# A first full kernel for a normalised-adjacency GNN layer followed by a GCN and selective-scan (Mamba) layer, written with explicit semaphores on all five engines

A Trainium2 kernel in raw Bass, reviewed for correctness before it was run.

## The reference

~~~python
import numpy as np
import jax
import jax.numpy as jnp
def _softmax(x, axis=-1):
    return jax.nn.softmax(x, axis=axis)
def _gelu(x):
    return jax.nn.gelu(x, approximate=True)
def _silu(x):
    return jax.nn.silu(x)
def _sigmoid(x):
    return jax.nn.sigmoid(x)
def _layernorm(x, axis=-1, eps=1e-05):
    m = jnp.mean(x, axis=axis, keepdims=True)
    v = jnp.var(x, axis=axis, keepdims=True)
    return (x - m) / jnp.sqrt(v + eps)
def _scatter_add(tgt, idx, src, axis=0):
    return tgt.at[idx].add(src)
def _segment_sum(src, seg, n):
    return jax.ops.segment_sum(src, seg, n)
kernel_name = 'mk_adj_preln_d2_adj_r2_7ee320'
def setup_inputs(seed: int=0):
    np.random.seed(seed)
    _w = jnp.asarray
    def _rec_inputs():
        import jax
        import jax.numpy as jnp
        _gk = jax.random.key(seed)
        x = -0.0005207 + 1.001 * jax.random.normal(jax.random.fold_in(_gk, 1), (8192, 128), jnp.float32)
        _a = jax.random.bernoulli(jax.random.fold_in(_gk, 2), 0.00195312, (8192, 8192))
        _a = jnp.logical_or(_a, jnp.swapaxes(_a, -1, -2))
        _a = jnp.logical_or(_a, jnp.eye(8192, dtype=bool))
        _af = _a.astype(jnp.float32)
        _af = _af * jax.random.uniform(jax.random.fold_in(_gk, 3), (8192, 8192), jnp.float32, 0.05, 1)
        adj = _af
        return (x, adj)
    x, adj = _rec_inputs()
    def _L0_gnn_setup():
        import jax, jax.numpy as jnp
        import numpy as np
        N = 4096
        F_IN = 128
        F_OUT = 128
        key = jax.random.key(seed)
        k1, k2, k3, k4 = jax.random.split(key, 4)
        x = jax.random.normal(k1, (N, F_IN), dtype=jnp.float32)
        adj = jax.random.uniform(k2, (N, N), dtype=jnp.float32)
        bound = 1.0 / np.sqrt(F_IN)
        W = jax.random.uniform(k3, (F_OUT, F_IN), dtype=jnp.float32, minval=-bound, maxval=bound)
        b = jax.random.uniform(k4, (F_OUT,), dtype=jnp.float32, minval=-bound, maxval=bound)
        return {'x': x, 'adj': adj, 'W': W, 'b': b}
    _L0_gnn_all = _L0_gnn_setup()
    _L0_gnn_in = {k: v for k, v in _L0_gnn_all.items() if k in ('W', 'b')}
    del _L0_gnn_all
    def _L1_gnn_setup():
        import jax, jax.numpy as jnp
        import numpy as np
        from jax import lax
        D_MODEL = 128
        D_STATE = 16
        D_CONV = 4
        EXPAND = 2
        D_INNER = EXPAND * D_MODEL
        DT_RANK = (D_MODEL + 15) // 16
        N = 2048
        EPS = 1e-05
        def _mamba(h, w_in, conv_w, conv_b, w_xp, w_dt, b_dt, A_log, D_skip, w_out):
            L = h.shape[0]
            xz = h @ w_in
            xc, z = (xz[:, :D_INNER], xz[:, D_INNER:])
            xpad = jnp.pad(xc, ((D_CONV - 1, 0), (0, 0)))
            xconv = sum((xpad[k:k + L] * conv_w[:, k] for k in range(D_CONV))) + conv_b
            u = jax.nn.silu(xconv)
            dbc = u @ w_xp
            dt = jax.nn.softplus(dbc[:, :DT_RANK] @ w_dt + b_dt)
            B = dbc[:, DT_RANK:DT_RANK + D_STATE]
            C = dbc[:, DT_RANK + D_STATE:]
            A = -jnp.exp(A_log)
            dA = jnp.exp(dt[:, :, None] * A[None])
            dBu = dt[:, :, None] * B[:, None, :] * u[:, :, None]
            def step(hst, inp):
                dAt, dBut, Ct = inp
                hst = dAt * hst + dBut
                return (hst, hst @ Ct)
            _, ys = lax.scan(step, jnp.zeros((D_INNER, D_STATE), h.dtype), (dA, dBu, C))
            y = ys + u * D_skip
            y = y * jax.nn.silu(z)
            return y @ w_out
        key = jax.random.key(seed)
        ks = jax.random.split(key, 16)
        x = jax.random.normal(ks[0], (N, D_MODEL), dtype=jnp.float32)
        a = jax.random.uniform(ks[1], (N, N), dtype=jnp.float32)
        adj = a / a.sum(axis=1, keepdims=True)
        s = lambda fi, fo: 1.0 / np.sqrt(fi)
        gcn_w = jax.random.uniform(ks[2], (D_MODEL, D_MODEL), jnp.float32, -s(D_MODEL, 0), s(D_MODEL, 0))
        gcn_b = jnp.zeros((D_MODEL,), jnp.float32)
        ln_g = jnp.ones((D_MODEL,), jnp.float32)
        ln_b = jnp.zeros((D_MODEL,), jnp.float32)
        w_in = jax.random.normal(ks[3], (D_MODEL, 2 * D_INNER), jnp.float32) * s(D_MODEL, 0)
        conv_w = jax.random.normal(ks[4], (D_INNER, D_CONV), jnp.float32) * s(D_CONV, 0)
        conv_b = jnp.zeros((D_INNER,), jnp.float32)
        w_xp = jax.random.normal(ks[5], (D_INNER, DT_RANK + 2 * D_STATE), jnp.float32) * s(D_INNER, 0)
        w_dt = jax.random.normal(ks[6], (DT_RANK, D_INNER), jnp.float32) * s(DT_RANK, 0)
        b_dt = jnp.log(jnp.expm1(jnp.exp(jax.random.uniform(ks[7], (D_INNER,), jnp.float32, np.log(0.001), np.log(0.1)))))
        A_log = jnp.log(jnp.broadcast_to(jnp.arange(1, D_STATE + 1, dtype=jnp.float32), (D_INNER, D_STATE)))
        D_skip = jnp.ones((D_INNER,), jnp.float32)
        w_out = jax.random.normal(ks[8], (D_INNER, D_MODEL), jnp.float32) * s(D_INNER, 0)
        return dict(x=x, adj=adj, gcn_w=gcn_w, gcn_b=gcn_b, ln_g=ln_g, ln_b=ln_b, w_in=w_in, conv_w=conv_w, conv_b=conv_b, w_xp=w_xp, w_dt=w_dt, b_dt=b_dt, A_log=A_log, D_skip=D_skip, w_out=w_out)
    _L1_gnn_all = _L1_gnn_setup()
    _L1_gnn_in = {k: v for k, v in _L1_gnn_all.items() if k in ('gcn_w', 'gcn_b', 'ln_g', 'ln_b', 'w_in', 'conv_w', 'conv_b', 'w_xp', 'w_dt', 'b_dt', 'A_log', 'D_skip', 'w_out')}
    del _L1_gnn_all
    return {'x': x, 'adj': adj, 'L0_gnn_W': _L0_gnn_in['W'], 'L0_gnn_b': _L0_gnn_in['b'], 'L1_gnn_gcn_w': _L1_gnn_in['gcn_w'], 'L1_gnn_gcn_b': _L1_gnn_in['gcn_b'], 'L1_gnn_ln_g': _L1_gnn_in['ln_g'], 'L1_gnn_ln_b': _L1_gnn_in['ln_b'], 'L1_gnn_w_in': _L1_gnn_in['w_in'], 'L1_gnn_conv_w': _L1_gnn_in['conv_w'], 'L1_gnn_conv_b': _L1_gnn_in['conv_b'], 'L1_gnn_w_xp': _L1_gnn_in['w_xp'], 'L1_gnn_w_dt': _L1_gnn_in['w_dt'], 'L1_gnn_b_dt': _L1_gnn_in['b_dt'], 'L1_gnn_A_log': _L1_gnn_in['A_log'], 'L1_gnn_D_skip': _L1_gnn_in['D_skip'], 'L1_gnn_w_out': _L1_gnn_in['w_out']}
def reference(x, adj, L0_gnn_W, L0_gnn_b, L1_gnn_gcn_w, L1_gnn_gcn_b, L1_gnn_ln_g, L1_gnn_ln_b, L1_gnn_w_in, L1_gnn_conv_w, L1_gnn_conv_b, L1_gnn_w_xp, L1_gnn_w_dt, L1_gnn_b_dt, L1_gnn_A_log, L1_gnn_D_skip, L1_gnn_w_out):
    import jax
    import jax.numpy as jnp
    def _L0_gnn_ref(x, adj, W, b):
        import jax, jax.numpy as jnp
        import numpy as np
        N = 4096
        F_IN = 128
        F_OUT = 128
        D = jnp.sum(adj, axis=1)
        d_inv_sqrt = jnp.power(D + 1e-09, -0.5)
        adj_norm = adj * d_inv_sqrt[:, None] * d_inv_sqrt[None, :]
        h = adj_norm @ x
        out = h @ W.T + b
        return jax.nn.relu(out)
    def _L1_gnn_ref(x, adj, gcn_w, gcn_b, ln_g, ln_b, w_in, conv_w, conv_b, w_xp, w_dt, b_dt, A_log, D_skip, w_out):
        import jax, jax.numpy as jnp
        import numpy as np
        from jax import lax
        D_MODEL = 128
        D_STATE = 16
        D_CONV = 4
        EXPAND = 2
        D_INNER = EXPAND * D_MODEL
        DT_RANK = (D_MODEL + 15) // 16
        N = 2048
        EPS = 1e-05
        def _mamba(h, w_in, conv_w, conv_b, w_xp, w_dt, b_dt, A_log, D_skip, w_out):
            L = h.shape[0]
            xz = h @ w_in
            xc, z = (xz[:, :D_INNER], xz[:, D_INNER:])
            xpad = jnp.pad(xc, ((D_CONV - 1, 0), (0, 0)))
            xconv = sum((xpad[k:k + L] * conv_w[:, k] for k in range(D_CONV))) + conv_b
            u = jax.nn.silu(xconv)
            dbc = u @ w_xp
            dt = jax.nn.softplus(dbc[:, :DT_RANK] @ w_dt + b_dt)
            B = dbc[:, DT_RANK:DT_RANK + D_STATE]
            C = dbc[:, DT_RANK + D_STATE:]
            A = -jnp.exp(A_log)
            dA = jnp.exp(dt[:, :, None] * A[None])
            dBu = dt[:, :, None] * B[:, None, :] * u[:, :, None]
            def step(hst, inp):
                dAt, dBut, Ct = inp
                hst = dAt * hst + dBut
                return (hst, hst @ Ct)
            _, ys = lax.scan(step, jnp.zeros((D_INNER, D_STATE), h.dtype), (dA, dBu, C))
            y = ys + u * D_skip
            y = y * jax.nn.silu(z)
            return y @ w_out
        h = jax.nn.relu(adj @ x @ gcn_w + gcn_b)
        mu = h.mean(-1, keepdims=True)
        var = h.var(-1, keepdims=True)
        h = (h - mu) * lax.rsqrt(var + EPS) * ln_g + ln_b
        return _mamba(h, w_in, conv_w, conv_b, w_xp, w_dt, b_dt, A_log, D_skip, w_out)
    h = jnp.maximum(_layernorm(x, axis=-1), 0.0)
    x = x + _L0_gnn_ref(h, adj, L0_gnn_W, L0_gnn_b)
    h = jnp.maximum(_layernorm(x, axis=-1), 0.0)
    x = x + _L1_gnn_ref(h, adj, L1_gnn_gcn_w, L1_gnn_gcn_b, L1_gnn_ln_g, L1_gnn_ln_b, L1_gnn_w_in, L1_gnn_conv_w, L1_gnn_conv_b, L1_gnn_w_xp, L1_gnn_w_dt, L1_gnn_b_dt, L1_gnn_A_log, L1_gnn_D_skip, L1_gnn_w_out)
    return x
_drawn_inputs = setup_inputs
def setup_inputs(seed=0):
    import zlib
    import numpy as np
    out = dict(_drawn_inputs(seed))
    spreads = {'L1_gnn_gcn_b': (0.0, 0.356),
     'L1_gnn_ln_g': (1.0, 0.2),
     'L1_gnn_ln_b': (0.0, 0.1),
     'L1_gnn_conv_b': (0.0, 0.1),
     'L1_gnn_D_skip': (1.0, 0.2)}
    factors = {'L1_gnn_w_dt': 3.691}
    for name, (base, spread) in spreads.items():
        noise = np.random.default_rng([zlib.crc32(name.encode()), seed]).standard_normal(out[name].shape)
        drawn = base * np.exp(spread * noise) if base else spread * noise
        out[name] = jnp.asarray(drawn.astype(out[name].dtype))
    for name, factor in factors.items():
        out[name] = (out[name] * factor).astype(out[name].dtype)
    return out
~~~

## The kernel

A first version; none has passed the check yet.

The kernel streams the 8192×8192 adjacency through a four-slot ring in three passes. Pass A sums degrees and forms the lower and diagonal products of layer 0. Pass B, from the last strip up, completes layer 0 and starts layer 1's upper products, and pass C finishes layer 1. In pass C a software pipeline of 16 slots per 512-row chunk interleaves those products with the normalisation, projections, convolution, softplus and one scan per state. B and C rows are broadcast over the partitions by a matmul on a three-term bf16 split. One SBUF arena is laid out twice so that everything fits.

~~~python
from contextlib import ExitStack
import concourse.bass as bass
from concourse import mybir
P = 128
N = 8192
F = 128
DI = 256
DS = 16
RANK = 8
HALVES = DI // P
STRIP = 1024
NS = N // STRIP
TPS = STRIP // P
BJ = 512
JT = BJ // P
NB = N // BJ
BPS = STRIP // BJ
BLOCK = JT * STRIP
MM = 512
RING = 4
T = 512
NCH = N // T
CPS = STRIP // T
CT = T // P
NBC = 2 * DS
KP = 3 * NBC
KD = KP + RANK
CONV = 4
LN_EPS = 1e-5
DEG_EPS = 1e-9
HSB = 4
F32 = mybir.dt.float32
BF16 = mybir.dt.bfloat16
ALU = mybir.AluOpType
ACT = mybir.ActivationFunctionType
def pass_a_order(i):
    lower, upper = list(range(BPS * i)), list(range(BPS * (i + 1), NB))
    total, products = len(lower) + len(upper), len(lower)
    return [(lower if (n + 1) * products // total > n * products // total else upper).pop(0) for n in range(total)]
def build(nc, adj, x, w0t, b0, gcn_w, gcn_b, ln_g, ln_b, w_in, conv_w, conv_b, w_x, w_dt, b_dt, a_log, d_skip,
          w_out, ident_in, out):
    x1_dram = nc.dram_tensor("x1_scratch", (P, N // P * F), F32, kind="Internal").ap()
    upper1_dram = nc.dram_tensor("upper1_scratch", (P, N), F32, kind="Internal").ap()
    loads = [("A", i, s) for i in range(NS) for s in pass_a_order(i)]
    loads += [("B", i, s) for i in reversed(range(NS)) for s in reversed(range(BPS * (i + 1), NB))]
    loads += [("C", i, s) for i in range(NS) for s in range(BPS * (i + 1))]
    load_at = {key: q for q, key in enumerate(loads)}
    adds_at, blocks_at = {}, {}
    adds = blocks = 0
    for i in range(NS):
        for n, s in enumerate(pass_a_order(i)):
            adds += n > 0
            adds_at[load_at["A", i, s]] = adds + (n == 0)
            if s < BPS * i:
                blocks += 1
                blocks_at[load_at["A", i, s]] = blocks
        adds += BPS
    adds_per_strip = NB - 1
    assert adds == NS * adds_per_strip
    for q, (phase, _, _) in enumerate(loads):
        if phase != "A":
            blocks += 1
            blocks_at[q] = blocks
    FIRST_SLOT, LAST_SLOT = -DS, NCH * DS + 8
    products = {g: [] for g in range(FIRST_SLOT - 1, LAST_SLOT)}
    for i in range(NS):
        mms = [(i, s, a, h) for s in range(BPS * (i + 1)) for a in range(JT) for h in range(STRIP // MM)]
        if i == 0:
            products[FIRST_SLOT - 1] += mms
            continue
        start, end = DS * (CPS * i - 3) + 4, DS * (CPS * i - 1) + 2
        for n, mm in enumerate(mms):
            products[start + n * (end - start) // len(mms)].append(mm)
    misc = []
    for g in range(FIRST_SLOT, LAST_SLOT):
        k, n = divmod(g, DS)
        if n == 5 and 0 <= k - 1 < NCH:
            misc.append(("out", k - 1))
        if 0 <= k + 1 < NCH:
            misc += {3: [("gcn", k + 1)], 6: [("tr", k + 1)], 7: [("xz0", k + 1)], 8: [("xz1", k + 1)],
                     9: [("xz2", k + 1)], 10: [("xz3", k + 1)], 11: [("dbc", k + 1)],
                     12: [("dt0", k + 1), ("dt1", k + 1)]}.get(n, [])
    misc_at = {key: m for m, key in enumerate(misc)}
    with ExitStack() as ctx:
        def sb(name, shape, dt=F32):
            return ctx.enter_context(nc.sbuf_tensor(name, shape, dt))
        def sem(name):
            return ctx.enter_context(nc.semaphore(name))
        ring = sb("ring", [P, RING, BLOCK])
        diag_h1 = sb("diag_h1", [P, BPS * BLOCK])
        diag = diag_h1[:, :].rearrange("p (b c) -> p b c", b=BPS)
        h1 = diag_h1[:, 0:N]
        arena = sb("arena", [P, 3 * N])
        h0 = arena[:, 0:N]
        part = arena[:, N:2 * N]
        top = [2 * N]
        def work(cols):
            top[0] += cols
            assert top[0] <= 3 * N
            return arena[:, top[0] - cols:top[0]]
        xs = [work(STRIP) for _ in range(2)]
        after_xs = top[0]
        rowacc = work(BLOCK)
        top[0] = after_xs
        s0 = work(STRIP)
        pre = work(STRIP)
        x1 = [work(STRIP) for _ in range(2)]
        l1_stage = work(STRIP)
        top[0] = 0
        def work2(*dims):
            size = 1
            for d in dims:
                size *= d
            v = work(size)
            if len(dims) == 2:
                v = v.rearrange("p (a b) -> p a b", a=dims[0])
            return v
        s1 = work2(STRIP)
        l1_part = s1
        gbuf = work2(CT, F)
        h_t = work2(T)
        xcp = [work2(HALVES, T + CONV) for _ in range(2)]
        cv = work2(HALVES, T)
        u = [work2(HALVES, T) for _ in range(2)]
        sz = [work2(HALVES, T) for _ in range(2)]
        bcv = work2(T)
        dt = [work2(HALVES, T) for _ in range(2)]
        w = [work2(HALVES, T) for _ in range(2)]
        da = [work2(HALVES, T) for _ in range(2)]
        dbu = work2(HALVES, T)
        hs = [work2(HALVES, T) for _ in range(HSB)]
        csb = [work2(T) for _ in range(2)]
        yg = work2(HALVES, T)
        x1t = [work2(CT, F) for _ in range(2)]
        parts = [sb(f"parts{i}", [KP, T], BF16) for i in range(2)]
        ident = sb("ident", [P, P])
        pick = sb("pick", [KP, NBC], BF16)
        ones = sb("ones", [P, 1])
        w0t_sb = sb("w0t_sb", [P, F])
        b0_sb = sb("b0_sb", [P, F])
        gw_sb = sb("gw_sb", [P, F])
        gb_sb = sb("gb_sb", [P, F])
        ln_sb = sb("ln_sb", [P, 2])
        w_in_sb = sb("w_in_sb", [P, 2 * DI])
        conv_sb = sb("conv_sb", [P, HALVES, CONV])
        cols_sb = sb("cols_sb", [P, 3, HALVES])
        wx_sb = sb("wx_sb", [P, HALVES, KD])
        wdt_sb = sb("wdt_sb", [P, DI])
        a_sb = sb("a_sb", [P, HALVES, DS])
        wo_sb = sb("wo_sb", [P, HALVES, F])
        state = sb("state", [P, HALVES, DS])
        dcol = sb("dcol", [P, N // P])
        stats = sb("stats", [P, TPS, 6])
        mv = sb("mv", [P, TPS, 2])
        base = sb("base", [P, TPS])
        minus_half = sb("minus_half", [P, TPS])
        rstd = sb("rstd", [P, TPS])
        nmr = sb("nmr", [P, TPS])
        ps = ctx.enter_context(nc.psum_tensor("ps", [P, 8, MM], F32))
        acc0 = [ps[:, 0:2, :], ps[:, 2:4, :]]
        ps_deg = ps[:, 4, 0:TPS]
        acc1 = ps[:, 4:6, :]
        ps_w = ps[:, 6:8, :]
        acc_c = ps[:, 2:4, :]
        y_ps = ps[:, 0:2, :]
        b_ps = [ps[:, 4, :], ps[:, 5, :]]
        c_ps = ps[:, 6, :]
        m_ps = ps[:, 7, :]
        weights_in = sem("weights_in")
        ring_in = [sem(f"ring_in{i}") for i in range(RING)]
        diag_in = [sem(f"diag_in{i}") for i in range(BPS)]
        xs_in = [sem(f"xs_in{i}") for i in range(2)]
        consts_done = sem("consts_done")
        a_done = sem("a_done")
        dve_step = sem("dve_step")
        adds_done = sem("adds_done")
        blocks_done = sem("blocks_done")
        diag_done = sem("diag_done")
        fold_done = sem("fold_done")
        base_ready = sem("base_ready")
        pow_done = sem("pow_done")
        norm_ready = sem("norm_ready")
        normed = sem("normed")
        h0_ready = sem("h0_ready")
        part_ready = sem("part_ready")
        layer0_sum = sem("layer0_sum")
        s0_ready = sem("s0_ready")
        w_done = sem("w_done")
        x1_ready = sem("x1_ready")
        x1_out = [sem(f"x1_out{i}") for i in range(2)]
        l1_staged = sem("l1_staged")
        l1_out = sem("l1_out")
        l1_back = sem("l1_back")
        s1_ready = sem("s1_ready")
        misc_full = sem("misc_full")
        misc_free = sem("misc_free")
        act_step = sem("act_step")
        conv_done = sem("conv_done")
        u_ready = sem("u_ready")
        sz_ready = sem("sz_ready")
        parts_ready = sem("parts_ready")
        ex_ready = sem("ex_ready")
        w1_ready = sem("w1_ready")
        log_ready = sem("log_ready")
        dt_ready = sem("dt_ready")
        b_ready = sem("b_ready")
        c_ready = sem("c_ready")
        c_copied = sem("c_copied")
        da_ready = sem("da_ready")
        dbu_done = sem("dbu_done")
        scan_done = sem("scan_done")
        state_saved = sem("state_saved")
        mult_done = sem("mult_done")
        pair_done = sem("pair_done")
        nsum_done = sem("nsum_done")
        y_free = sem("y_free")
        yg_ready = sem("yg_ready")
        x1t_in = [sem(f"x1t_in{i}") for i in range(2)]
        o_ready = sem("o_ready")
        out_done = [sem(f"out_done{i}") for i in range(2)]
        NORM_C = 2 * NS
        block = ctx.enter_context(nc.Block())
        def tile_of(h, t):
            return h[:, t * F:(t + 1) * F]
        def rows(v, n):
            return v.rearrange("p (t f) -> p t f", t=n)
        def halves(v):
            return v.rearrange("p (h c) -> p h c", c=MM)
        def evacuated(eng, kind, k):
            eng.wait_ge(misc_free, misc_at[kind, k] + 1)
        weight_loads = [
            (ident[:, :], ident_in), (w0t_sb[:, :], w0t), (b0_sb[:, :], b0.to_broadcast([P, F])),
            (gw_sb[:, :], gcn_w), (gb_sb[:, :], gcn_b.to_broadcast([P, F])),
            (ln_sb[:, 0:1], ln_g), (ln_sb[:, 1:2], ln_b), (w_in_sb[:, :], w_in),
            (conv_sb[:, :, :], conv_w), (cols_sb[:, 0, :], conv_b), (cols_sb[:, 1, :], b_dt),
            (cols_sb[:, 2, :], d_skip), (a_sb[:, :, :], a_log), (wo_sb[:, :, :], w_out),
            (wdt_sb[KP:KD, :], w_dt), (wx_sb[:, :, KP:KD], w_x[:, :, 0:RANK]),
        ] + [(wx_sb[:, :, r * NBC:(r + 1) * NBC], w_x[:, :, RANK:RANK + NBC]) for r in range(3)]
        n_weights = len(weight_loads)
        @block.sync
        def _(sp):
            def load(q):
                _, i, s = loads[q]
                old = q - RING
                if old >= 0:
                    if old in adds_at:
                        sp.wait_ge(adds_done, adds_at[old])
                    if old in blocks_at:
                        sp.wait_ge(blocks_done, blocks_at[old])
                    sp.wait_ge(ring_in[q % RING], 16 * (q // RING))
                sp.dma_start(ring[:, q % RING, :], adj[s, i]).then_inc(ring_in[q % RING], 16)
            for i in range(NS):
                for s in pass_a_order(i):
                    load(load_at["A", i, s])
                for b in range(BPS):
                    if i:
                        sp.wait_ge(adds_done, adds_per_strip * i)
                        sp.wait_ge(diag_done, i)
                        sp.wait_ge(diag_in[b], 16 * i)
                    sp.dma_start(diag[:, b, :], adj[BPS * i + b, i]).then_inc(diag_in[b], 16)
            for q, (phase, _, _) in enumerate(loads):
                if phase != "A":
                    load(q)
        @block.gpsimd
        def _(pool):
            nc.gpsimd.memset(ones[:, :], 1.0).then_inc(consts_done, 1)
            nc.gpsimd.memset(minus_half[:, :], -0.5).then_inc(consts_done, 1)
            nc.gpsimd.memset(state[:, :, :], 0.0).then_inc(consts_done, 1)
            def power(m, cols):
                pool.wait_ge(base_ready, m + 1)
                if m == 0:
                    pool.wait_ge(consts_done, 3)
                else:
                    pool.wait_ge(norm_ready, m)
                nc.gpsimd.tensor_tensor(rstd[:, 0:cols], base[:, 0:cols], minus_half[:, 0:cols],
                                        ALU.pow).then_inc(pow_done, 1)
            for m in range(3 * NS):
                power(m, TPS)
            for g in range(FIRST_SLOT, LAST_SLOT):
                k, n = divmod(g, DS)
                if n == 4 and 0 <= k + 1 < NCH:
                    power(3 * NS + k + 1, CT)
                if 0 <= k < NCH:
                    buf = hs[g % HSB]
                    pool.wait_ge(scan_done, 2 * (g + 1))
                    nc.gpsimd.tensor_copy(state[:, :, n:n + 1], buf[:, :, T - 1:T]).then_inc(state_saved, 1)
                    pool.wait_ge(state_saved, g + 1)
                    pool.wait_ge(c_copied, g + 1)
                    nc.gpsimd.tensor_tensor(buf, buf, csb[g % 2].unsqueeze(1).to_broadcast([P, HALVES, T]),
                                            ALU.mult).then_inc(mult_done, 1)
                    if n % 2:
                        pool.wait_ge(mult_done, g + 1)
                        even = hs[(g - 1) % HSB]
                        nc.gpsimd.tensor_tensor(even, even, buf, ALU.add).then_inc(pair_done, 1)
        @block.vector
        def _(dve):
            steps = [0]
            def step(ins):
                steps[0] += 1
                ins.then_inc(dve_step, 1)
                dve.wait_ge(dve_step, steps[0])
            powers = [0]
            def norm_stats(tiles):
                n = len(tiles)
                for t, v in enumerate(tiles):
                    ins = nc.vector.bn_stats(stats[:, t, :], v)
                step(ins)
                for t in range(n):
                    ins = nc.vector.bn_aggr(mv[:, t, :], stats[:, t, :])
                step(ins)
                powers[0] += 1
                nc.vector.tensor_scalar(base[:, 0:n], mv[:, 0:n, 1], LN_EPS, None, ALU.add).then_inc(base_ready, 1)
            def norm_bias(n):
                dve.wait_ge(pow_done, powers[0])
                nc.vector.scalar_tensor_tensor(nmr[:, 0:n], mv[:, 0:n, 0], -1.0, rstd[:, 0:n],
                                               ALU.mult, ALU.mult).then_inc(norm_ready, 1)
            dve.wait_ge(weights_in, 16 * n_weights)
            dve.wait_ge(consts_done, 3)
            for r in range(3):
                step(nc.vector.tensor_copy(pick[r * NBC:(r + 1) * NBC, :],
                                           ident[r * NBC:(r + 1) * NBC, r * NBC:(r + 1) * NBC]))
            dve.wait_ge(a_done, 1)
            step(nc.vector.tensor_scalar(a_sb[:, :, :], a_sb[:, :, :], -1.0, None, ALU.mult))
            total_adds = 0
            rowacc_blocks = rowacc
            for i in range(NS):
                order = [("ring", load_at["A", i, s]) for s in pass_a_order(i)] + [("diag", b) for b in range(BPS)]
                def arrived(where):
                    kind, q = where
                    if kind == "ring":
                        dve.wait_ge(ring_in[q % RING], 16 * (q // RING + 1))
                        return ring[:, q % RING, :]
                    dve.wait_ge(diag_in[q], 16 * (i + 1))
                    return diag[:, q, :]
                dve.wait_ge(xs_in[i % 2], 16 * (i // 2 + 1))
                if i:
                    dve.wait_ge(normed, i)
                norm_stats([tile_of(xs[i % 2], t) for t in range(TPS)])
                norm_bias(TPS)
                if i:
                    dve.wait_ge(fold_done, i)
                first, second = arrived(order[0]), arrived(order[1])
                total_adds += 1
                nc.vector.tensor_tensor(rowacc_blocks, first, second, ALU.add).then_inc(adds_done, 1)
                for where in order[2:]:
                    v = arrived(where)
                    dve.wait_ge(adds_done, total_adds)
                    total_adds += 1
                    nc.vector.tensor_tensor(rowacc_blocks, rowacc_blocks, v, ALU.add).then_inc(adds_done, 1)
                dve.wait_ge(fold_done, i + 1)
                dve.wait_ge(normed, i + 1)
                powers[0] += 1
                nc.vector.tensor_scalar(base[:, :], ps_deg, DEG_EPS, None, ALU.add).then_inc(base_ready, 1)
                dve.wait_ge(pow_done, powers[0])
                deg = dcol[:, i * TPS:(i + 1) * TPS]
                nc.vector.tensor_copy(deg, rstd[:, :]).then_inc(norm_ready, 1)
                dve.wait_ge(norm_ready, powers[0])
                hv = rows(h0[:, i * STRIP:(i + 1) * STRIP], TPS)
                nc.vector.tensor_tensor(hv, hv, deg.unsqueeze(2).to_broadcast([P, TPS, F]),
                                        ALU.mult).then_inc(h0_ready, 1)
            for n, i in enumerate(reversed(range(NS))):
                mine = part[:, i * STRIP:(i + 1) * STRIP]
                if n == 0:
                    dve.wait_ge(part_ready, NS)
                else:
                    dve.wait_ge(layer0_sum, n)
                    dve.wait_ge(w_done, n)
                    nc.vector.tensor_tensor(halves(s0), acc0[i % 2], halves(mine), ALU.add).then_inc(s0_ready, 1)
                dve.wait_ge(w_done, n + 1)
                deg = dcol[:, i * TPS:(i + 1) * TPS].unsqueeze(2).to_broadcast([P, TPS, F])
                pv = rows(pre, TPS)
                step(nc.vector.tensor_tensor(pv, ps_w.rearrange("p b (t f) -> p (b t) f", f=F), deg, ALU.mult))
                step(nc.vector.tensor_tensor(pv, pv, b0_sb[:, :].unsqueeze(1).to_broadcast([P, TPS, F]), ALU.add))
                dve.wait_ge(xs_in[n % 2], 16 * (NS // 2 + n // 2 + 1))
                if n >= 2:
                    dve.wait_ge(x1_out[n % 2], 16 * (n // 2))
                if n:
                    dve.wait_ge(normed, NS + n)
                nc.vector.scalar_tensor_tensor(x1[n % 2], pre, 0.0, xs[n % 2], ALU.max, ALU.add)\
                    .then_inc(x1_ready, 1)
                dve.wait_ge(x1_ready, n + 1)
                norm_stats([tile_of(x1[n % 2], t) for t in range(TPS)])
                norm_bias(TPS)
            for g in range(FIRST_SLOT, LAST_SLOT):
                k, n = divmod(g, DS)
                pk, qk = k + 1, k - 1
                if 0 <= k < NCH:
                    if n == 0:
                        dve.wait_ge(dt_ready, 2 * (k + 1))
                    dve.wait_ge(b_ready, g + 1)
                    if g:
                        dve.wait_ge(scan_done, 2 * g)
                    nc.vector.tensor_tensor(dbu, w[k % 2], b_ps[g % 2].unsqueeze(1).to_broadcast([P, HALVES, T]),
                                            ALU.mult).then_inc(dbu_done, 1)
                    dve.wait_ge(dbu_done, g + 1)
                    dve.wait_ge(da_ready, g + 1)
                    if k:
                        dve.wait_ge(state_saved, g - DS + 1)
                    if g // 2 >= HSB // 2:
                        dve.wait_ge(nsum_done, g // 2 - HSB // 2 + 1)
                    for h in range(HALVES):
                        nc.vector.tensor_tensor_scan(hs[g % HSB][:, h, :], da[g % 2][:, h, :], dbu[:, h, :],
                                                     state[:, h, n:n + 1], ALU.mult, ALU.add).then_inc(scan_done, 1)
                if n == 2 and pk < NCH and pk % CPS == 0:
                    i = pk // CPS
                    dve.wait_ge(blocks_done, blocks_at[load_at["C", i, BPS * (i + 1) - 1]])
                    if i < NS - 1:
                        dve.wait_ge(l1_back, 16 * (i + 1))
                        nc.vector.tensor_tensor(halves(s1), acc_c, halves(l1_part), ALU.add).then_inc(s1_ready, 1)
                    else:
                        dve.wait_ge(misc_full, misc_at["gcn", pk - 1] + 1)
                        nc.vector.tensor_copy(halves(s1), acc_c).then_inc(s1_ready, 1)
                if n == 3 and 0 <= qk < NCH:
                    dve.wait_ge(nsum_done, DS // 2 * (qk + 1))
                    if qk:
                        dve.wait_ge(misc_full, misc_at["out", qk - 1] + 1)
                    for h in range(HALVES):
                        ins = nc.vector.scalar_tensor_tensor(yg[:, h, :], u[qk % 2][:, h, :], cols_sb[:, 2, h:h + 1],
                                                             y_ps[:, h, :], ALU.mult, ALU.add)
                    ins.then_inc(y_free, 1)
                    dve.wait_ge(y_free, qk + 1)
                    nc.vector.tensor_tensor(yg, yg, sz[qk % 2], ALU.mult).then_inc(yg_ready, 1)
                if n == 4 and pk < NCH:
                    dve.wait_ge(misc_full, misc_at["gcn", pk] + 1)
                    if pk:
                        dve.wait_ge(misc_full, misc_at["tr", pk - 1] + 1)
                    nc.vector.tensor_tensor(gbuf, rows(m_ps, CT), gb_sb[:, :].unsqueeze(1).to_broadcast([P, CT, F]),
                                            ALU.add).then_inc(misc_free, 1)
                    dve.wait_ge(misc_free, misc_at["gcn", pk] + 1)
                    step(nc.vector.tensor_scalar(gbuf, gbuf, 0.0, None, ALU.max))
                    dve.wait_ge(normed, NORM_C + pk)
                    norm_stats([gbuf[:, t, :] for t in range(CT)])
                if n == 5 and pk < NCH:
                    norm_bias(CT)
                if n == 5 and 0 <= qk < NCH:
                    dve.wait_ge(misc_full, misc_at["out", qk] + 1)
                    dve.wait_ge(x1t_in[qk % 2], 16 * (qk // 2 + 1))
                    nc.vector.tensor_tensor(x1t[qk % 2], rows(m_ps, CT), x1t[qk % 2], ALU.add)\
                        .then_inc(misc_free, 1)
                if n in (8, 9) and pk < NCH:
                    h = n - 8
                    xc = xcp[pk % 2][:, h, :]
                    if pk:
                        ins = nc.vector.tensor_copy(xc[:, 1:CONV], xcp[(pk - 1) % 2][:, h, T + 1:T + CONV])
                    else:
                        ins = nc.vector.memset(xc[:, 1:CONV], 0.0)
                    step(ins)
                    evacuated(dve, f"xz{h}", pk)
                    acc = cv[:, h, :]
                    step(nc.vector.tensor_scalar(acc, xc[:, 1:1 + T], conv_sb[:, h, 0:1], cols_sb[:, 0, h:h + 1],
                                                 ALU.mult, ALU.add))
                    for tap in range(1, CONV):
                        ins = nc.vector.scalar_tensor_tensor(acc, xc[:, 1 + tap:1 + tap + T],
                                                             conv_sb[:, h, tap:tap + 1], acc, ALU.mult, ALU.add)
                        if tap < CONV - 1:
                            step(ins)
                    ins.then_inc(conv_done, 1)
                if n == 12 and pk < NCH:
                    pb = parts[pk % 2]
                    evacuated(dve, "dbc", pk)
                    step(nc.vector.tensor_copy(pb[:, :], bcv[0:KP, :]))
                    step(nc.vector.tensor_tensor(bcv[0:KP, :], bcv[0:KP, :], pb[:, :], ALU.subtract))
                    for r in (1, 2):
                        ins = nc.vector.tensor_copy(pb[r * NBC:(r + 1) * NBC, :], bcv[r * NBC:(r + 1) * NBC, :])
                    step(ins)
                    third = slice(2 * NBC, 3 * NBC)
                    step(nc.vector.tensor_tensor(bcv[third, :], bcv[third, :], pb[third, :], ALU.subtract))
                    nc.vector.tensor_copy(pb[third, :], bcv[third, :]).then_inc(parts_ready, 1)
                ex, w1 = w[pk % 2], dt[pk % 2]
                if n == 13 and pk < NCH:
                    dve.wait_ge(ex_ready, pk + 1)
                    step(nc.vector.tensor_scalar(w1, ex, 1.0, None, ALU.add))
                    nc.vector.scalar_tensor_tensor(ex, w1, -1.0, ex, ALU.add, ALU.subtract).then_inc(w1_ready, 1)
                    dve.wait_ge(w1_ready, pk + 1)
                    step(nc.vector.scalar_tensor_tensor(ex, cv, 0.0, ex, ALU.max, ALU.subtract))
                if n == 14 and pk < NCH:
                    dve.wait_ge(log_ready, pk + 1)
                    nc.vector.tensor_tensor(dt[pk % 2], ex, w1, ALU.add).then_inc(dt_ready, 1)
                    dve.wait_ge(dt_ready, 2 * pk + 1)
                    dve.wait_ge(u_ready, pk + 1)
                    nc.vector.tensor_tensor(w[pk % 2], dt[pk % 2], u[pk % 2], ALU.mult).then_inc(dt_ready, 1)
        @block.tensor
        def _(pe):
            def arrived(q):
                pe.wait_ge(ring_in[q % RING], 16 * (q // RING + 1))
                return ring[:, q % RING, :]
            def product(acc, h, s, blk, start, stop, todo=None):
                for a in range(JT):
                    for c in range(STRIP // MM):
                        last = nc.tensor.matmul(acc[:, c, :], tile_of(h, JT * s + a),
                                                blk[:, a * STRIP + c * MM:a * STRIP + (c + 1) * MM],
                                                start=start and a == 0, stop=stop and a == JT - 1)
                return last
            pe.wait_ge(consts_done, 3)
            for i in range(NS):
                if i >= 2:
                    pe.wait_ge(part_ready, i - 1)
                first = True
                for s in pass_a_order(i):
                    if s < BPS * i:
                        pe.wait_ge(h0_ready, s // BPS + 1)
                        product(acc0[i % 2], h0, s, arrived(load_at["A", i, s]), first, False)\
                            .then_inc(blocks_done, 1)
                        first = False
                pe.wait_ge(adds_done, adds_per_strip * (i + 1))
                if i:
                    pe.wait_ge(h0_ready, i)
                for t in range(TPS):
                    for a in range(JT):
                        last = nc.tensor.matmul(ps_deg[:, t:t + 1],
                                                rowacc[:, a * STRIP + t * P:a * STRIP + (t + 1) * P], ones[:, :],
                                                start=a == 0, stop=a == JT - 1)
                last.then_inc(fold_done, 1)
                pe.wait_ge(h0_ready, i + 1)
                for b in range(BPS):
                    pe.wait_ge(diag_in[b], 16 * (i + 1))
                    last = product(acc0[i % 2], h0, BPS * i + b, diag[:, b, :], first, b == BPS - 1)
                    first = False
                last.then_inc(diag_done, 1)
            def through_w(n, i):
                if n == 0:
                    pe.wait_ge(part_ready, NS)
                    src = part[:, i * STRIP:(i + 1) * STRIP]
                else:
                    pe.wait_ge(s0_ready, n)
                    pe.wait_ge(x1_ready, n)
                    src = s0
                for t in range(TPS):
                    last = nc.tensor.matmul(ps_w[:, t // CT, t % CT * F:(t % CT + 1) * F],
                                            src[:, t * P:(t + 1) * P], w0t_sb[:, :], start=True, stop=True)
                last.then_inc(w_done, 1)
            pe.wait_ge(weights_in, 16 * n_weights)
            through_w(0, NS - 1)
            for n, i in enumerate(reversed(range(NS - 1))):
                blocks = list(reversed(range(BPS * (i + 1), NB)))
                jobs = []
                for m, s in enumerate(blocks):
                    jobs.append((0, s))
                    if m == 0 and n:
                        jobs.append(("w", None))
                    if m < len(blocks) - BPS:
                        jobs.append((1, s))
                jobs += [(1, s) for s in blocks[-BPS:]]
                for layer, s in jobs:
                    if layer == "w":
                        through_w(n, i + 1)
                        continue
                    q = load_at["B", i, s]
                    blk = arrived(q)
                    if layer == 0:
                        if s == blocks[0]:
                            if n < 2:
                                pe.wait_ge(part_ready, NS)
                            else:
                                pe.wait_ge(s0_ready, n - 1)
                        last = product(acc0[i % 2], h0, s, blk, s == blocks[0], s == blocks[-1])
                        if s == blocks[-1]:
                            last.then_inc(layer0_sum, 1)
                    else:
                        pe.wait_ge(normed, NS + NS - s // BPS)
                        if s == blocks[0] and n:
                            pe.wait_ge(l1_staged, n)
                        product(acc1, h1, s, blk, s == blocks[0], s == blocks[-1]).then_inc(blocks_done, 1)
            through_w(NS - 1, 0)
            def c_products(mms):
                for i, s, a, c in mms:
                    q = load_at["C", i, s]
                    blk = arrived(q) if (a, c) == (0, 0) else ring[:, q % RING, :]
                    if (s, a, c) == (0, 0, 0):
                        pe.wait_ge(normed, NORM_C)
                        if i:
                            pe.wait_ge(s1_ready, i)
                    last = nc.tensor.matmul(acc_c[:, c, :], tile_of(h1, JT * s + a),
                                            blk[:, a * STRIP + c * MM:a * STRIP + (c + 1) * MM],
                                            start=s == 0 and a == 0, stop=s == BPS * (i + 1) - 1 and a == JT - 1)
                    if (a, c) == (JT - 1, STRIP // MM - 1):
                        last.then_inc(blocks_done, 1)
            def use_misc(key):
                m = misc_at[key]
                if m:
                    pe.wait_ge(misc_free, m)
            c_products(products[FIRST_SLOT - 1])
            for g in range(FIRST_SLOT, LAST_SLOT):
                k, n = divmod(g, DS)
                pk, qk = k + 1, k - 1
                if 0 <= g + 1 < NCH * DS:
                    kk, nn = divmod(g + 1, DS)
                    pe.wait_ge(parts_ready, kk + 1)
                    if g + 1 >= 2:
                        pe.wait_ge(dbu_done, g)
                    pv = parts[kk % 2]
                    nc.tensor.matmul(b_ps[(g + 1) % 2], pick[:, nn:nn + 1].to_broadcast([KP, P]), pv[:, :],
                                     start=True, stop=True).then_inc(b_ready, 1)
                    if g + 1:
                        pe.wait_ge(c_copied, g + 1)
                    nc.tensor.matmul(c_ps, pick[:, DS + nn:DS + nn + 1].to_broadcast([KP, P]), pv[:, :],
                                     start=True, stop=True).then_inc(c_ready, 1)
                G, odd = divmod(g - 4, 2)
                if not odd and 0 <= G < NCH * DS // 2:
                    pe.wait_ge(pair_done, G + 1)
                    first = G % (DS // 2) == 0
                    if first and G:
                        pe.wait_ge(y_free, G // (DS // 2))
                    if G == 0:
                        pe.wait_ge(normed, NORM_C)
                    for h in range(HALVES):
                        last = nc.tensor.matmul(y_ps[:, h, :], ident[:, :], hs[2 * G % HSB][:, h, :],
                                                start=first, stop=G % (DS // 2) == DS // 2 - 1)
                    last.then_inc(nsum_done, 1)
                if pk < NCH:
                    if n == 3:
                        pe.wait_ge(s1_ready, pk // CPS + 1)
                        use_misc(("gcn", pk))
                        for t in range(CT):
                            c = pk % CPS * T + t * P
                            last = nc.tensor.matmul(m_ps[:, t * F:(t + 1) * F], s1[:, c:c + P], gw_sb[:, :],
                                                    start=True, stop=True)
                        last.then_inc(misc_full, 1)
                if n == 5 and 0 <= qk < NCH:
                    pe.wait_ge(yg_ready, qk + 1)
                    use_misc(("out", qk))
                    for t in range(CT):
                        for h in range(HALVES):
                            last = nc.tensor.matmul(m_ps[:, t * F:(t + 1) * F], yg[:, h, t * P:(t + 1) * P],
                                                    wo_sb[:, h, :], start=h == 0, stop=h == HALVES - 1)
                    last.then_inc(misc_full, 1)
                if pk < NCH:
                    if n == 6:
                        pe.wait_ge(normed, NORM_C + pk + 1)
                        use_misc(("tr", pk))
                        for t in range(CT):
                            last = nc.tensor.transpose(m_ps[:, t * P:(t + 1) * P], gbuf[:, t, :], ident[:, :])
                        last.then_inc(misc_full, 1)
                    if 7 <= n <= 10:
                        c = n - 7
                        evacuated(pe, "tr", pk)
                        use_misc((f"xz{c}", pk))
                        nc.tensor.matmul(m_ps, w_in_sb[:, c * P:(c + 1) * P], h_t, start=True, stop=True)\
                            .then_inc(misc_full, 1)
                    if n == 11:
                        pe.wait_ge(u_ready, pk + 1)
                        use_misc(("dbc", pk))
                        for h in range(HALVES):
                            last = nc.tensor.matmul(m_ps[0:KD, :], wx_sb[:, h, :], u[pk % 2][:, h, :],
                                                    start=h == 0, stop=h == HALVES - 1)
                        last.then_inc(misc_full, 1)
                    if n == 12:
                        for h in range(HALVES):
                            evacuated(pe, "dbc", pk)
                            use_misc((f"dt{h}", pk))
                            nc.tensor.matmul(m_ps, wdt_sb[KP:KD, h * P:(h + 1) * P], bcv[KP:KD, :],
                                             start=True, stop=True).then_inc(misc_full, 1)
                c_products(products[g])
        @block.scalar
        def _(act):
            for dst, src in weight_loads:
                act.dma_start(dst, src).then_inc(weights_in, 16)
            def load_xs(n, i):
                act.dma_start(xs[n % 2], x[:, i * STRIP:(i + 1) * STRIP]).then_inc(xs_in[n % 2], 16)
            def normalise(src, dst, n, func):
                for t in range(n):
                    last = nc.scalar.activation(dst[t], src[t], func, bias=nmr[:, t:t + 1], scale=rstd[:, t:t + 1])
                last.then_inc(normed, 1)
            load_xs(0, 0)
            load_xs(1, 1)
            act.wait_ge(weights_in, 16 * n_weights)
            nc.scalar.activation(a_sb[:, :, :], a_sb[:, :, :], ACT.Exp).then_inc(a_done, 1)
            def move_part(i):
                act.wait_ge(diag_done, i + 1)
                nc.scalar.activation(halves(part[:, i * STRIP:(i + 1) * STRIP]), acc0[i % 2], ACT.Copy).then_inc(part_ready, 1)
            for i in range(NS):
                act.wait_ge(norm_ready, 2 * i + 1)
                normalise([tile_of(xs[i % 2], t) for t in range(TPS)],
                          [tile_of(h0, i * TPS + t) for t in range(TPS)], TPS, ACT.Relu)
                act.wait_ge(normed, i + 1)
                m = i + 2
                load_xs(m, m if m < NS else 2 * NS - 1 - m)
                if i:
                    move_part(i - 1)
            move_part(NS - 1)
            for n, i in enumerate(reversed(range(NS))):
                if n:
                    act.wait_ge(blocks_done, blocks_at[load_at["B", i, BPS * (i + 1)]])
                    if n > 1:
                        act.wait_ge(l1_out, 16 * (n - 1))
                    nc.scalar.activation(halves(l1_stage), acc1, ACT.Copy).then_inc(l1_staged, 1)
                    act.wait_ge(l1_staged, n)
                    act.dma_start(upper1_dram[:, i * STRIP:(i + 1) * STRIP], l1_stage).then_inc(l1_out, 16)
                act.wait_ge(norm_ready, 2 * NS + n + 1)
                if n == 0:
                    act.wait_ge(diag_done, NS)
                normalise([tile_of(x1[n % 2], t) for t in range(TPS)],
                          [tile_of(h1, i * TPS + t) for t in range(TPS)], TPS, ACT.Relu)
                act.dma_start(x1_dram[:, i * STRIP:(i + 1) * STRIP], x1[n % 2]).then_inc(x1_out[n % 2], 16)
                m = n + 2
                if m < NS:
                    act.wait_ge(x1_ready, n + 1)
                    load_xs(m, NS - 1 - m)
            def load_x1t(k):
                act.dma_start(x1t[k % 2], rows(x1_dram[:, k * T:(k + 1) * T], CT)).then_inc(x1t_in[k % 2], 16)
            for b in range(2):
                act.wait_ge(x1_out[b], 16 * NS // 2)
            act.wait_ge(l1_out, 16 * (NS - 1))
            act.wait_ge(w_done, NS)
            act.wait_ge(normed, NORM_C)
            for g in range(FIRST_SLOT, LAST_SLOT):
                k, n = divmod(g, DS)
                pk, qk = k + 1, k - 1
                if 0 <= g + 1 < NCH * DS:
                    kk, nn = divmod(g + 1, DS)
                    act.wait_ge(c_ready, g + 2)
                    if g + 1 >= 2:
                        act.wait_ge(mult_done, g)
                    nc.scalar.activation(csb[(g + 1) % 2], c_ps, ACT.Copy).then_inc(c_copied, 1)
                    if nn == 0:
                        act.wait_ge(dt_ready, 2 * kk + 1)
                    if g + 1 >= 2:
                        act.wait_ge(scan_done, 2 * g)
                    for h in range(HALVES):
                        last = nc.scalar.activation(da[(g + 1) % 2][:, h, :], dt[kk % 2][:, h, :], ACT.Exp,
                                                    scale=a_sb[:, h, nn:nn + 1])
                    last.then_inc(da_ready, 1)
                if n == 0 and pk < NCH and pk % CPS == 0 and pk // CPS < NS - 1:
                    i = pk // CPS
                    if pk:
                        act.wait_ge(misc_full, misc_at["gcn", pk - 1] + 1)
                    act.dma_start(l1_part, upper1_dram[:, i * STRIP:(i + 1) * STRIP]).then_inc(l1_back, 16)
                if n == 1 and 0 <= k < NCH:
                    if k >= 2:
                        act.wait_ge(out_done[k % 2], 16 * (k // 2))
                    load_x1t(k)
                ex, w1 = w[pk % 2], dt[pk % 2]
                if pk < NCH:
                    def evacuate(key, dst, src, **more):
                        act.wait_ge(misc_full, misc_at[key] + 1)
                        nc.scalar.activation(dst, src, ACT.Identity if more else ACT.Copy, **more)\
                            .then_inc(misc_free, 1)
                    if n == 5:
                        act.wait_ge(norm_ready, 3 * NS + pk + 1)
                        g4 = [gbuf[:, t, :] for t in range(CT)]
                        normalise(g4, g4, CT, ACT.Identity)
                    if n == 6:
                        evacuate(("tr", pk), h_t, m_ps, scale=ln_sb[:, 0:1], bias=ln_sb[:, 1:2])
                    if n in (7, 8):
                        if pk >= 2:
                            act.wait_ge(conv_done, HALVES * pk)
                        evacuate((f"xz{n - 7}", pk), xcp[pk % 2][:, n - 7, CONV:CONV + T], m_ps)
                    if n in (9, 10):
                        if pk >= 2:
                            act.wait_ge(yg_ready, pk - 1)
                        evacuate((f"xz{n - 7}", pk), sz[pk % 2][:, n - 9, :], m_ps)
                    if n == 10:
                        act.wait_ge(conv_done, HALVES * (pk + 1))
                        nc.scalar.activation(u[pk % 2], cv, ACT.Silu).then_inc(u_ready, 1)
                        evacuated(act, "xz3", pk)
                        nc.scalar.activation(sz[pk % 2], sz[pk % 2], ACT.Silu).then_inc(sz_ready, 1)
                    if n == 11:
                        evacuate(("dbc", pk), bcv[0:KD, :], m_ps[0:KD, :])
                    if n == 12:
                        for h in range(HALVES):
                            evacuate((f"dt{h}", pk), cv[:, h, :], m_ps, bias=cols_sb[:, 1, h:h + 1],
                                     scale=1.0)
                        evacuated(act, "dt1", pk)
                        nc.scalar.activation(ex, cv, ACT.Abs).then_inc(act_step, 1)
                        act.wait_ge(act_step, pk + 1)
                        nc.scalar.activation(ex, ex, ACT.Exp, scale=-1.0).then_inc(ex_ready, 1)
                    if n == 13:
                        act.wait_ge(w1_ready, pk + 1)
                        nc.scalar.activation(w1, w1, ACT.Ln).then_inc(log_ready, 1)
                if n == 6 and 0 <= qk < NCH:
                    act.wait_ge(misc_free, misc_at["out", qk] + 1)
                    act.dma_start(rows(out[:, qk * T:(qk + 1) * T], CT), x1t[qk % 2]).then_inc(out_done[qk % 2], 16)
            for b in range(2):
                act.wait_ge(out_done[b], 16 * NCH // 2)
def kernel(x, adj, L0_gnn_W, L0_gnn_b, L1_gnn_gcn_w, L1_gnn_gcn_b, L1_gnn_ln_g, L1_gnn_ln_b, L1_gnn_w_in,
           L1_gnn_conv_w, L1_gnn_conv_b, L1_gnn_w_xp, L1_gnn_w_dt, L1_gnn_b_dt, L1_gnn_A_log, L1_gnn_D_skip,
           L1_gnn_w_out):
    import numpy as np
    import concourse.bacc as bacc
    from concourse.bass_utils import run_bass_kernel_spmd
    def by_halves(a):
        a = np.asarray(a)
        return a.reshape(HALVES, P, -1).transpose(1, 0, 2)
    def column(a):
        return np.asarray(a).reshape(P, 1)
    laid_out = {
        "adj": np.asarray(adj).reshape(NS, STRIP, NB, JT, P).transpose(2, 0, 4, 3, 1).reshape(NB, NS, P, BLOCK),
        "x": np.asarray(x).reshape(N // P, P, F).transpose(1, 0, 2).reshape(P, N),
        "w0t": np.asarray(L0_gnn_W).T,
        "b0": np.asarray(L0_gnn_b).reshape(1, F),
        "gcn_w": L1_gnn_gcn_w,
        "gcn_b": np.asarray(L1_gnn_gcn_b).reshape(1, F),
        "ln_g": column(L1_gnn_ln_g),
        "ln_b": column(L1_gnn_ln_b),
        "w_in": L1_gnn_w_in,
        "conv_w": by_halves(L1_gnn_conv_w),
        "conv_b": by_halves(L1_gnn_conv_b)[:, :, 0],
        "w_x": by_halves(L1_gnn_w_xp),
        "w_dt": L1_gnn_w_dt,
        "b_dt": by_halves(L1_gnn_b_dt)[:, :, 0],
        "a_log": by_halves(L1_gnn_A_log),
        "d_skip": by_halves(L1_gnn_D_skip)[:, :, 0],
        "w_out": by_halves(L1_gnn_w_out),
        "ident_in": np.eye(P, dtype=np.float32),
    }
    nc = bacc.Bacc("TRN2", target_bir_lowering=False, num_devices=1)
    arrays, args = {}, {}
    for name, a in laid_out.items():
        arrays[name] = np.ascontiguousarray(a)
        args[name] = nc.dram_tensor(name, arrays[name].shape, F32, kind="ExternalInput").ap()
    out = nc.dram_tensor("out", (P, N), F32, kind="ExternalOutput").ap()
    build(nc, out=out, **args)
    got = run_bass_kernel_spmd(nc, [arrays], core_ids=[0]).results[0]["out"]
    return np.ascontiguousarray(got.reshape(P, N // P, F).transpose(1, 0, 2).reshape(N, F))
~~~

## The check

The check is the build for the chip, then a run in the instruction-level simulator with its race detector on. The run must end, and the outputs must be finite and agree with the reference within bounds. The ways it can end:

A. it passes
B. a data race: two accesses to the same memory (SBUF, PSUM or DRAM) that nothing orders, a PSUM bank conflict among them
C. a semaphore race: a wait that different increments can meet, or an increment or clear that is not ordered with a wait and can change what the wait sees
D. deadlock or hang: instructions wait on each other for ever, whether the build finds the cycle, the simulator stops, or the run times out
E. NaN or inf turns up in an output or on the way
F. wrong values: finite, but they differ from the reference by more than the check allows
G. a read of memory that was never written or still holds another tile's data, or an access out of bounds
H. the build refuses the kernel: no space, an operand or instruction that the hardware rules do not allow, or a check of the builder such as low-precision accumulation
I. the chip stops the program with an error

## The review, before the run

**Space.** `ring`, `diag_h1` and `arena` take 64+32+96 KiB and the small tensors about 10.3 KiB, so roughly 202.3 KiB. The Trainium skill's SBUF page gives about 208 KiB usable. `work` ends at column 23552 and `work2` at 24080, both below 24576. PSUM is exactly eight banks.

**Ring.**
- Each strip makes 15 adds (14 ring blocks, two diagonal), matching `adds_per_strip`.
- Block counts are 56 in A, 56 in B and 72 in C. In B, `blocks_done` rises only on the layer-1 product. The delayed `blocks[-BPS:]` keep load order, so `blocks_at` holds.
- SP waits on adds, blocks and its own earlier load before reusing a slot.

**Pass A.**
- `rstd` is overwritten for the degree only after `base_ready`, which DVE issues behind `dve.wait_ge(normed, i + 1)`.
- `rowacc` is protected by `fold_done`, and `acc0[i % 2]` by `part_ready, i - 1`.
- `norm_ready` rises 16 times in A and 8 in B, so the C waits at `3 * NS + pk + 1` agree.

**Pass B.**
- PE needs `s0_ready, n - 1` before reusing `acc0`, `l1_staged, n` before `acc1`, and `x1_ready, n` before `ps_w`.
- `through_w(n, i + 1)` comes after the first layer-0 block and before the layer-1 blocks that need its `h1`. No cycle results.
- `h1` overwrites `diag` only after `diag_done, NS`.

**Arena change.** ACT waits for both `x1_out`, `l1_out`, `w_done, NS` and `normed, NORM_C` before its first C write. DVE has seen `w_done` 8, and hears from ACT before it writes over `x1` or `l1_stage`.

**Pass C, per slot g.**
- `b_ps` alternates banks 4 and 5 behind `dbu_done, g`. `c_ps` waits `c_copied, g + 1`. `csb` waits `mult_done, g`, and `da` waits `scan_done, 2 * g`.
- `hs[g % 4]` was last used by pair g//2−2. The wait `nsum_done, g // 2 - HSB // 2 + 1` covers it, the odd buffer included through `pair_done`.
- At slot 16c+4 PE waits `y_free, c`, which DVE gives at 16c+3. DVE there needs `nsum_done` 8c, which PE gives at 16c+2.
- `m_ps` is a strict chain. Job m starts at `misc_free >= m`, so increments from ACT and DVE cannot swap. The `misc` list matches PE order (3, 5, 6 to 12).
- `sz_ready` is never waited on. DVE's wait for the later ACT `dbc` evacuation orders `sz` anyway.
- `u` and `sz` are reused two chunks later behind `yg_ready, pk - 1`; `xcp` is reused behind `conv_done, HALVES * pk`.
- `s1` is both DMA target and sum. The DMA waits for `gcn` of pk−1, and the last strip waits directly.
- The tail runs to slot 263. G=127 is at 258, the last `out` at 261 and its store at 262. Final `out_done` is 128 per buffer.

**Layout and numerics.**
- The adjacency transpose gives [column, (a, row)], right for both product and degree. The convolution taps start at index 1 with three history columns, so index 0 is never read.
- `wx_sb` is written in all 104 columns. The three-term split rebuilds B and C at nearly fp32 accuracy.
- Softplus uses max(x,0)+ln(1+e) with a rounding correction and is finite for large |x|.

**Least trust.** The matmul on `wdt_sb[KP:KD, ...]` and `bcv[KP:KD, :]` starts at partition 96 with K=8. The Trainium skill's TensorE page lists 96 as a legal row start, so the hardware rule permits it; a stricter builder assertion is the remaining risk. `ALU.pow` on GpSimd is another unconfirmed builder matter. Pool writes `state[:, :, n]` while DVE reads a neighbouring column. The bytes are disjoint, so only a coarse detector would object.

Chances: A 0.64, B 0.07, C 0.03, D 0.04, E 0.02, F 0.05, G 0.02, H 0.12, I 0.01.

Forecast: A

## The result

The version passed the check.

## Why

The pass agrees with the orders below, which are read from the code. No variant with a part left out was run, so each broken form is marked not run.

**PSUM groups.** `start=True` clears the written-bits of a whole bank in the quadrants written, so two groups that each begin with `start=True` may not be unfinished at once in the same bank and quadrant.
- In `m_ps`, the "out" job loops `for t` outside `for h`, so each 128-column group closes before the next starts.
- With the loops swapped, the later starts would clear the earlier groups' bits, and their `h=1` products would overwrite instead of add. On a chip, finite wrong values would follow (not run).
- `acc_c[:, c, :]` and `y_ps[:, h, :]` stay open across slots, but each half has a bank to itself.

**One semaphore, two incrementers.** ACT and DVE both raise `misc_free`. `use_misc` makes job m wait for `misc_free >= m`, and each evacuation waits for its own `misc_full`, so only one increment can be outstanding. Without that wait, PE could overwrite `m_ps` before it was evacuated, and one engine's increment could stand in for the other's (not run).

**Scan buffers.**
- At slot 16c+4 DVE waits for `nsum_done` 8c+1. PE gives it in slot 16c+4, after `y_free` c.
- DVE raises `y_free` c in slot 16c+3, after `nsum_done` 8c. PE gave that in slot 16c+2.
- The chain only moves forward. Moving the `yg` step from n == 3 to n == 5 would put `y_free` behind DVE's own wait at n == 4, which is a deadlock (not run).

**Buffers with several roles.**
- `cv` holds the convolution, then dt before softplus. ACT overwrites it only after `misc_full` for dt0. PE reaches dt0 after dbc, which waited for `u_ready`, so the Silu read is finished.
- `w` and `dt` also serve as `ex` and `w1`. `act.wait_ge(w1_ready, pk + 1)` orders the correction's read of `w1` before the in-place `Ln`, and its DVE twin orders the correction before DVE's next use of `ex`.
- In `bcv`, DVE rewrites partitions 0 to 95 while PE reads 96 to 103. The rank rows were placed last, so the two are disjoint.

**Arena and diagonal.**
- `rowacc` covers exactly `s0`, `pre` and both `x1`. PE's fold precedes the `w_done` that DVE awaits before writing `pre`.
- `h1` takes over `diag` only after `act.wait_ge(diag_done, NS)`. PE's `adds_done` wait comes before its diagonal products, so `diag_done` also covers DVE's reads.
- ACT passes `x1_out`, `l1_out`, `w_done` and `normed` before the second layout is used.

**s1.** For a strip i from 1 on, the products end before slot 16(2i−1)+2, where DVE adds them to `l1_part` or, for the last strip, copies them. The reload of `l1_part` waits for the preceding `gcn`. The last strip has no reload and takes that wait itself: `dve.wait_ge(misc_full, misc_at["gcn", pk - 1] + 1)`. By the code this wait repeats one that DVE has already made: 14 slots earlier, at n == 4, it waited for the same `gcn` count before filling `gbuf`.

**Numerics.** Softplus works on `exp(-|x|)`, so it cannot overflow, and the rounding of `1 + e` is added back. The three bf16 terms keep B and C near fp32.

**Not settled.** A pass does not show the error margin. It also does not show how the detector credits orders that rest only on an engine finishing in order: `sz_ready` is never waited on, and several loops signal on their last instruction only.

## On a chip

Nothing shown ran on a chip. The Trainium skill's ScalarE: Activation LUTs page measures `exp` up to 165 ULP off, and nothing shown says whether the simulator models those tables, so the numeric margin of the repeated `Exp`, `Ln` and `Silu` is open. By the code, the order of the `Silu` into `sz` before DVE's read also rests on a later ACT instruction's completion implying the earlier one's.

## The review in hindsight

The forecast was right. What decided it was working pass C by slot numbers: "At slot 16c+4 PE waits `y_free, c`, which DVE gives at 16c+3", together with the `nsum_done` count that "covers it, the odd buffer included through `pair_done`". That closed both the reuse of `hs` and the most likely cycle. Reading `m_ps` as a strict chain closed the semaphore with two incrementers.

The 0.12 on H rested on the K=8 matmul at partition 96 and on `ALU.pow` on GpSimd, and the build took both. The worry about neighbouring `state` columns did not come true either.

One real gap: the review never asked whether two accumulation groups are open at once in one bank. That is one way `m_ps`, `ps_deg`, `acc_c` and `y_ps` could have given finite wrong values on a chip. It also passed over the second roles of `cv`, `w` and `dt` and the partition split of `bcv`. These hold, but the low chances for B and F were given without examining them.

## What to carry to other kernels

In a hand-synchronised pipeline, give every wait and its matching increment a slot number and check that each increment comes earlier in a consistent order; that exposes cycles. For reuse, also name every earlier access to the buffer and the wait that covers it. When several jobs share a PSUM bank, check the loop nest: each group must close before the next `start` in the same bank and quadrants, because a start clears the whole bank's written-bits in the quadrants it writes. Where two engines raise one semaphore, look for the wait that keeps only one increment outstanding.
